# A change to a kernel

A Trainium2 kernel in raw Bass. Each change is traced through the code before it is run; then its result is given, and at the end why.

## The inputs

The reference program's inputs, by name, type and shape:

~~~text
L0_attn_x: float32 [2, 2048, 256]
L0_attn_Wq_w: float32 [256, 256]
L0_attn_Wq_b: float32 [256]
L0_attn_Wk_w: float32 [256, 256]
L0_attn_Wk_b: float32 [256]
L0_attn_Wv_w: float32 [256, 256]
L0_attn_Wv_b: float32 [256]
L0_attn_convq_w: float32 [256, 256, 3]
L0_attn_convq_b: float32 [256]
L0_attn_convk_w: float32 [256, 256, 3]
L0_attn_convk_b: float32 [256]
L0_attn_qproj_w: float32 [256, 512]
L0_attn_qproj_b: float32 [256]
L0_attn_kproj_w: float32 [256, 512]
L0_attn_kproj_b: float32 [256]
L0_attn_tau1_w: float32 [512, 1, 3]
L0_attn_tau1_b: float32 [512]
L0_attn_tau2_w: float32 [16, 512, 1]
L0_attn_tau2_b: float32 [16]
L0_attn_del1_w: float32 [512, 1, 3]
L0_attn_del1_b: float32 [512]
L0_attn_del2_w: float32 [16, 512, 1]
L0_attn_del2_b: float32 [16]
L0_attn_out_w: float32 [256, 256]
L0_attn_out_b: float32 [256]
L0_ffn_weight: float32 [256, 256]
L0_ffn_bias: float32 [256]
L0_ffn_delta_w: float32 [256, 8]
L0_ffn_delta_act: float32 [1]
~~~

## The kernel

This version passes the check below. Parts that the changes do not touch are left out, as marked.

~~~python
from contextlib import ExitStack
import concourse.bass as bass
from concourse import mybir
F32 = mybir.dt.float32
I32 = mybir.dt.int32
F32R = mybir.dt.float32r
BF16 = mybir.dt.bfloat16
ALU = mybir.AluOpType
ACT = mybir.ActivationFunctionType
AX = mybir.AxisListType
P = 128
NB, L, D = 2, 2048, 256
H, DK = 16, 16
CT = D // P
TAPS = 3
LP = L + TAPS - 1
CH = 512
NQ = L // CH
NCHUNK = NB * NQ
TT = CH // P
HG = 4
NG = NB * H // HG
NIT = NG * NQ
KT = L // P
HALF = P // 2
HH = HG // 2
K_PARTS = (0, 0, 1)
Q_PARTS = (0, 1, 0)
TERMS = len(K_PARTS)
ROW_AUG = TERMS * DK
ROW_MAX = ROW_AUG + 2
K_S = ROW_MAX
K_ST = ROW_MAX + 2
VW = DK + 1
ZW = 64
BLOCK = 32
NBLK = D // BLOCK
EPS = 1e-5
TINY = 1e-30
LN2 = 0.6931471805599453
EXPONENT = 0x7F800000
THREE = ((0, 0), (0, 1), (1, 0))
GROUP_DMAS = 2 * (2 * TERMS + 1)
def chain(eng, sem, base=0):
    count = [0]
    def link(instruction):
        count[0] += 1
        instruction.then_inc(sem, 1)
        eng.wait_ge(sem, base + count[0])
    link.count = count
    return link
def high(eng, part, x):
    return eng.tensor_copy(part, x)
def low(eng, part, x, high_part):
    return eng.tensor_tensor(part, x, high_part.bitcast(F32), ALU.subtract)
def quantise(nc, link, v, x, n, work, scratch, small, factor):
    p2, sc, rs = small
    blocks = lambda t: t.rearrange("p n (k e) -> p (n k) e", e=BLOCK)
    wide = lambda t: t.unsqueeze(2).broadcast_to([P, n * NBLK, BLOCK])
    link(nc.vector.tensor_reduce(p2, blocks(x), AX.X, ALU.max, apply_absolute_value=True))
    link(nc.vector.tensor_scalar(p2, p2, TINY, None, ALU.max))
    link(nc.vector.tensor_scalar(p2.bitcast(I32), p2.bitcast(I32), EXPONENT, None, ALU.bitwise_and))
    if factor.shape[-1] == 1:
        link(nc.vector.tensor_scalar(sc, p2, 0.25, factor, ALU.mult, ALU.mult))
    else:
        link(nc.vector.scalar_tensor_tensor(sc, p2, 0.25, factor, ALU.mult, ALU.mult))
    link(nc.vector.reciprocal(rs, sc))
    link(nc.vector.tensor_tensor(blocks(work), blocks(x), wide(rs), ALU.mult))
    link(nc.vector.tensor_scalar(work, work, 6.0, -6.0, ALU.min, ALU.max))
    link(nc.vector.tensor_scalar(scratch.bitcast(I32), work.bitcast(I32), EXPONENT, None, ALU.bitwise_and))
    link(nc.vector.tensor_scalar(scratch, scratch, 1.0, 0.75 * 2.0**23, ALU.max, ALU.mult))
    link(nc.vector.tensor_tensor(work, work, scratch, ALU.add))
    link(nc.vector.tensor_tensor(work, work, scratch, ALU.subtract))
    return nc.vector.tensor_tensor(blocks(v), blocks(work), wide(sc), ALU.mult)
def layer_kernel(nc, t, out):
    dram = lambda name, shape, dt: nc.dram_tensor(name, shape, dt, kind="Internal").ap()
# ... lines 77 to 83 left out
    with ExitStack() as top:
        def sb(ctx, name, shape, dt=F32):
            return ctx.enter_context(nc.sbuf_tensor(name, shape, dt))
        def sem(name):
            return top.enter_context(nc.semaphore(name))
        ps = top.enter_context(nc.psum_tensor("ps", [P, 8, CH], F32))
        k_set = sb(top, "k_set", [P, 2, HH, L], F32R)
        q_set = sb(top, "q_set", [P, 2, HH, L], F32R)
        v_all = sb(top, "v_all", [P, NB * KT, H, VW])
        ident_f = sb(top, "ident_f", [P, P])
# ... lines 94 to 98 left out
        dve_chain = sem("dve_chain")
        def group_load(eng, g, done, cols=slice(0, L)):
            b, h0 = g // (H // HG), g % (H // HG) * HG
            for n in range(GROUP_DMAS):
                half, r = n // (GROUP_DMAS // 2), n % (GROUP_DMAS // 2)
                heads = slice(h0 + HH * half, h0 + HH * (half + 1))
                base = HALF * half
                if r < 2 * TERMS:
                    dst, src, parts = (k_set, k_parts, K_PARTS) if r < TERMS else (q_set, q_parts, Q_PARTS)
                    r %= TERMS
                    eng.dma_start(dst[base + DK * r:base + DK * (r + 1), g % 2, :, cols].bitcast(F32),
                                  src[parts[r], b, heads, :, cols].rearrange("h d l -> d h l")).then_inc(done, 16)
                else:
                    eng.dma_start(k_set[base + ROW_AUG:base + ROW_AUG + 2, g % 2, :, cols].bitcast(F32),
                                  delta_parts[:, b, heads, cols]).then_inc(done, 16)
        loads_of = lambda groups: 16 * GROUP_DMAS * (NQ + groups - 1)
        UNITS = HH * TT * NQ
        LEAD = 12
        DEFER = 3
        items = []
        for j in range(NIT):
            for u in range(UNITS):
                items.append((j, u))
                if u == DEFER - 1 and j > 0:
                    items.append((j - 1, "rows"))
        items.append((NIT - 1, "rows"))
        rows_at = {j: s for s, (j, u) in enumerate(items) if u == "rows"}
        lead_in = items.index((1, LEAD))
        PER = UNITS + 1
        SLOTS = 2 * KT
        s_bank = lambda s: 4 + 2 * (s % 2)
        mx = sb(top, "mx", [P, 2, 2, HH, TT, NQ])
        s_full, s_free = sem("s_full"), sem("s_free")
        nm_ready, group_loaded = sem("nm_ready"), sem("group_loaded")
        def rows_of(half, count):
            return slice(HALF * half, HALF * half + count)
        def s_unit(pe, s):
            j, u = items[s]
            if s >= 2:
                pe.wait_ge(s_free, s - 1)
            g, lo = j // NQ, j % NQ * CH
            if u == 0 and j % NQ == 0:
                pe.wait_ge(group_loaded, loads_of(g + 1))
            qt, jh, kc = u // (HH * NQ), u // NQ % HH, u % NQ
            for half in range(2):
                r = rows_of(half, K_S)
                last = nc.tensor.matmul(ps[:, s_bank(s) + half, :], q_set[r, g % 2, jh, lo + qt * P:lo + (qt + 1) * P],
                                        k_set[r, g % 2, jh, kc * CH:(kc + 1) * CH], start=True, stop=True)
            last.then_inc(s_full, 1)
        def max_unit(dve, s):
            j, u = items[s]
            dve.wait_ge(s_full, s + 1)
            qt, jh, kc = u // (HH * NQ), u // NQ % HH, u % NQ
            b0 = s_bank(s)
            nc.vector.tensor_reduce(mx[:, j % 2, :, jh, qt, kc], ps[:, b0:b0 + 2, :], AX.X, ALU.max).then_inc(s_free, 1)
        early = top.enter_context(ExitStack())
        x_c = sb(early, "x_c", [P, 2, CT, CH + TAPS - 1])
        x_p = sb(early, "x_p", [P, 2, 2, CT, CH + TAPS - 1], F32R)
        m_p = sb(early, "m_p", [P, 2, 2, CT, TAPS, D], F32R)
        wv_t = sb(early, "wv_t", [P, CT, D])
        wv_p = sb(early, "wv_p", [P, 2, CT, D], F32R)
        side_bias = sb(early, "side_bias", [P, 2, CT, 3])
        dw_w = sb(early, "dw_w", [P, 2, CT, 2, TAPS])
        dw_b = sb(early, "dw_b", [P, 2, CT, 2])
        pw_w = sb(early, "pw_w", [P, 2, CT * 2, H])
        pw_b = sb(early, "pw_b", [48, 1])
        w_in = sb(early, "w_in", [P, 2, CT, D])
        biases = sb(early, "biases", [P, 3, 2, CT])
        da = sb(early, "da", [P, 1])
        hid = sb(early, "hid", [P, 2, CT, 2, CH])
        qx = sb(early, "qx", [P, CT, CH])
        k_sp = sb(early, "k_sp", [P, CT, 2, CH], F32R)
        q_sp = sb(early, "q_sp", [P, CT, 2, CH], F32R)
        td = sb(early, "td", [48, CH])
        d_sp = sb(early, "d_sp", [48, 2, CH], F32R)
        tau_r = sb(early, "tau_r", [P, CT, CH])
        b_in, b_conv, b_proj = (biases[:, k] for k in range(3))
        v_flat = v_all[:].rearrange("p n h w -> p (n h w)")
        W_CONV, W_PROJ = 2 * CT * TAPS * D, 2 * 2 * CT * D
        conv = v_flat[:, 0:W_CONV].rearrange("p (s m t c) -> p s m t c", s=2, m=CT, t=TAPS)
        proj = v_flat[:, W_CONV:W_CONV + W_PROJ].rearrange("p (s m o) -> p s m o", s=2, m=2 * CT)
# ... lines 180 to 195 left out
        v_full, v_evac = sem("v_full"), sem("v_evac")
        k_stored, q_stored = sem("k_stored"), sem("q_stored")
        d_stored, tau_stored, tau_loaded = sem("d_stored"), sem("tau_stored"), sem("tau_loaded")
        N_DW = 8
        V_BANK, TD_BANK = 2, 3
        COMBOS = [(k, c, r) for c in range(CT) for r in range(2) for k in range(2)]
        PRE_STEP = {4: (0, 0, 0, 0, 0, 0, 2), 5: (0, 0, 1, 1, 1, 1, 1), 6: (0, 0, 1, 1, 1, 1, 1), 7: (2, 2, 2, 2, 2, 2, 4)}
        pre_at, PRE = {}, 0
        for n, counts in PRE_STEP.items():
            for place, count in enumerate(counts):
                pre_at[n, place] = range(PRE, PRE + count)
                PRE += count
        def edges(n):
            q = n % NQ
            cols = [(0, slice(1 if q == 0 else 0, CH - 1 if q == NQ - 1 else CH))]
            if q == 0:
                cols.append((1, slice(0, 1)))
            if q == NQ - 1:
                cols.append((2, slice(CH - 1, CH)))
            return cols
        def x_load(eng, n):
            b, lo = n // NQ, n % NQ * CH
            eng.dma_start(x_c[:, n % 2], t["x_t"][:, :, b, lo:lo + CH + TAPS - 1].rearrange("c p l -> p c l")).then_inc(x_loaded[n % 2], 16)
        with nc.Block() as block:
            @block.sync
            def _(sp):
                def store_parts(dst, src, n, o, done):
                    b, lo = n // NQ, n % NQ * CH
                    sp.dma_start(dst[:, b, 2 * HG * o:2 * HG * (o + 1), :, lo:lo + CH].rearrange("t h d l -> (h d) t l"),
                                 src[:, o].bitcast(F32)).then_inc(done, 16)
                for s in (1, 0):
                    side = "qk"[s]
                    sp.dma_start(proj[:, s, CT:], t[f"proj{side}"].rearrange("(a p) o -> p a o", p=P)[:, CT:]).then_inc(w_loaded[s], 16)
                    sp.dma_start(conv[:, s], t[f"conv{side}"].rearrange("(a p) t c -> p a t c", p=P)).then_inc(w_loaded[s], 16)
                    sp.dma_start(proj[:, s, :CT], t[f"proj{side}"].rearrange("(a p) o -> p a o", p=P)[:, :CT]).then_inc(w_in_loaded, 16)
                    sp.dma_start(w_in[:, s], t[f"w{side}"].rearrange("(a p) i -> p a i", p=P)).then_inc(w_in_loaded, 16)
                sp.dma_start(biases[:], t["biases"]).then_inc(w_in_loaded, 16)
                x_load(sp, 0)
                sp.dma_start(wv_t[:], t["wv"].rearrange("(a p) o -> p a o", p=P)).then_inc(wv_loaded, 16)
                sp.dma_start(bv_bc[:], t["bv"].partition_broadcast(P)).then_inc(wv_loaded, 16)
                x_load(sp, 1)
                for n in range(NCHUNK):
                    b, lo = n // NQ, n % NQ * CH
                    if n + 2 < NCHUNK:
                        sp.wait_ge(conv_done, 8 * n + 8)
                        sp.wait_ge(x_ready, n + 1)
                        x_load(sp, n + 2)
                    sp.wait_ge(td_ready, n + 1)
                    sp.dma_start(tau_rows[b, :, lo:lo + CH], td[0:H, :]).then_inc(tau_stored, 16)
                    sp.wait_ge(tau_stored, 16 * (n + 1))
                    if n > 0:
                        sp.wait_ge(q_evac, CT * n)
                    for o in range(CT):
                        src = tau_rows[b, 2 * HG * o:2 * HG * (o + 1), lo:lo + CH].unsqueeze(1).broadcast_to([2 * HG, DK, CH])
                        sp.dma_start(tau_r[:, o], src).then_inc(tau_loaded, 16)
                    if 0 < n <= NQ:
                        sp.wait_ge(k_stored, 16 * CT * n)
                        sp.wait_ge(q_stored, 16 * CT * n)
                        sp.wait_ge(d_stored, 16 * n)
                        group_load(sp, 0, group_loaded, slice((n - 1) * CH, n * CH))
                    for o in range(CT):
                        sp.wait_ge(k_split, CT * n + o + 1)
                        store_parts(k_parts, k_sp, n, o, k_stored)
                    sp.wait_ge(d_split, n + 1)
                    sp.dma_start(delta_parts[:, b, :, lo:lo + CH].rearrange("t h l -> h t l"), d_sp[32:32 + H].bitcast(F32)).then_inc(d_stored, 16)
                    for o in range(CT):
                        sp.wait_ge(q_split, CT * n + o + 1)
                        store_parts(q_parts, q_sp, n, o, q_stored)
                sp.wait_ge(k_stored, 16 * CT * NCHUNK)
                sp.wait_ge(q_stored, 16 * CT * NCHUNK)
                sp.wait_ge(d_stored, 16 * NCHUNK)
                sp.wait_ge(group_loaded, loads_of(1))
            @block.gpsimd
            def _(pool):
                nc.gpsimd.memset(ident_f[:], 0.0).then_inc(ident_ready, 1)
                nc.gpsimd.memset(eps_col[:], EPS).then_inc(ident_ready, 1)
                pool.wait_ge(ident_ready, 2)
                nc.gpsimd.affine_select(out=ident_f[:], in_=ident_f[:], compare_op=ALU.not_equal, fill=1.0, base=0,
                                        pattern=[[-1, P]], channel_multiplier=1).then_inc(ident_ready, 1)
                for n, ones in enumerate((k_set[:].bitcast(F32), q_set[:].bitcast(F32), v_all[:, :, :, DK:VW])):
                    if n == 2:
                        pool.wait_ge(beta_full, 2)
                    nc.gpsimd.memset(ones, 1.0).then_inc(ones_set, 1)
                    pool.wait_ge(ones_set, n + 1)
            @block.scalar
            def _(act):
                act.dma_start(fd[:], t["ffn_dw"].rearrange("(a p) k -> p a k", p=P)).then_inc(fd_loaded, 16)
                act.dma_start(da[:], t["ffn_da"].partition_broadcast(P)).then_inc(fd_loaded, 16)
                for k, name in enumerate(("tau", "del")):
                    act.dma_start(dw_w[:, k], t[f"{name}1w"].rearrange("(a p) r t -> p a r t", p=P)).then_inc(dw_loaded, 16)
                    act.dma_start(dw_b[:, k], t[f"{name}1b"].rearrange("(a p) r -> p a r", p=P)).then_inc(dw_loaded, 16)
# ... lines 287 to 305 left out
                def gelu(n):
                    for j, (k, c, r) in enumerate(COMBOS):
                        act.wait_ge(conv_done, 8 * n + j + 1)
                        nc.scalar.activation(hid[:, k, c, r], hid[:, k, c, r], ACT.Gelu).then_inc(gelu_done, 1)
                def k_highs(n, o):
                    act.wait_ge(k_full, CT * n + o + 1)
                    if n > 0:
                        act.wait_ge(k_stored, 16 * CT * n)
                    for which, cols in edges(n):
                        last = nc.scalar.activation(k_sp[:, o, 0, cols], ps[:, o, cols], ACT.Identity, bias=side_bias[:, 1, o, which:which + 1])
# ... lines 316 to 323 left out
                for n in range(NCHUNK):
# ... lines 325 to 328 left out
                    nc.scalar.activation(td[0:H, :], ps[0:H, TD_BANK, :], ACT.Sigmoid, bias=pw_b[0:H, :])
                    nc.scalar.activation(td[32:32 + H, :], ps[32:32 + H, TD_BANK, :], ACT.Sigmoid, bias=pw_b[32:32 + H, :]).then_inc(td_ready, 1)
                    if n + 1 < NCHUNK:
                        middle(n + 1, range(4))
# ... lines 333 to 339 left out
                    if n > 0:
                        act.wait_ge(d_stored, 16 * n)
                    nc.scalar.activation(d_sp[32:32 + H, 0], td[32:32 + H, :], ACT.Copy).then_inc(d_high, 1)
                    if n + 1 < NCHUNK:
                        split_high(n + 1)
                        gelu(n + 1)
                    for o in range(CT):
                        act.wait_ge(q_evac, CT * n + o + 1)
                        if n > 0:
                            act.wait_ge(q_stored, 16 * CT * n)
                        nc.scalar.activation(q_sp[:, o, 0], qx[:, o], ACT.Copy).then_inc(q_high, 1)
            @block.vector
            def _(dve):
                def tap(n, which, js):
                    for j in js:
                        k, c, r = COMBOS[j]
                        y_ = hid[:, k, c, r]
                        dve.wait_ge(mid_ready if which == 0 else tap_done, 8 * n + j + 1)
                        nc.vector.scalar_tensor_tensor(y_, x_c[:, n % 2, c, which:which + CH], dw_w[:, k, c, r, which:which + 1], y_, ALU.mult, ALU.add
                                                       ).then_inc(tap_done if which == 0 else conv_done, 1)
                def split_low(n):
                    dve.wait_ge(x_high, n + 1)
                    low(nc.vector, x_p[:, n % 2, 1], x_c[:, n % 2], x_p[:, n % 2, 0]).then_inc(x_ready, 1)
                def k_lows(n, o):
                    dve.wait_ge(k_high, CT * n + o + 1)
                    for which, cols in edges(n):
                        last = nc.vector.scalar_tensor_tensor(k_sp[:, o, 1, cols], ps[:, o, cols], side_bias[:, 1, o, which:which + 1],
                                                              k_sp[:, o, 0, cols].bitcast(F32), ALU.add, ALU.subtract)
                    last.then_inc(k_split, 1)
# ... lines 369 to 384 left out
                def q_lows(n, o):
                    dve.wait_ge(q_high, CT * n + o + 1)
                    low(nc.vector, q_sp[:, o, 1], qx[:, o], q_sp[:, o, 0]).then_inc(q_split, 1)
                def m_split(s, order):
                    for t_ in range(TAPS):
# ... lines 390 to 392 left out
                        if s == 0:
                            high(nc.vector, parts[0], src).then_inc(m_out, 1)
                            dve.wait_ge(m_out, 2 * n + 1)
                            low(nc.vector, parts[1], src, parts[0]).then_inc(m_out, 1)
                        else:
                            nc.vector.tensor_scalar(parts[0], src, DK ** -0.5, None, ALU.mult).then_inc(m_out, 1)
# ... lines 399 to 427 left out
                dve.wait_ge(wv_loaded, 32)
                high(nc.vector, wv_p[:, 0], wv_t[:]).then_inc(wv_high, 1)
                dve.wait_ge(wv_high, 1)
                low(nc.vector, wv_p[:, 1], wv_t[:], wv_p[:, 0]).then_inc(wv_ready, 1)
                dve.wait_ge(dw_loaded, 16 * N_DW)
                tap(0, 0, range(8))
                m_split(0, 1)
                side_bias_of(1, 0)
                tap(0, 2, range(8))
                for o in range(CT):
                    k_lows(0, o)
                def pre_max(n, place):
                    for s in pre_at.get((n, place), ()):
                        max_unit(dve, s)
                for n in range(NCHUNK):
                    more = n + 1 < NCHUNK
                    if n == 0:
                        v_bias(n, 0)
                    if more:
                        tap(n + 1, 0, range(4))
                    pre_max(n, 0)
# ... lines 449 to 467 left out
                    dve.wait_ge(d_high, n + 1)
                    low(nc.vector, d_sp[32:32 + H, 1], td[32:32 + H], d_sp[32:32 + H, 0]).then_inc(d_split, 1)
                    q_scale(n, 0)
                    pre_max(n, 5)
# ... lines 472 to 476 left out
            def _(pe):
# ... lines 478 to 495 left out
                def beta(s, order):
                    for o in range(CT):
                        cols = slice(P * o, P * (o + 1))
                        for k in range(TAPS):
                            group = [(d_t[:, s, c, k, cols], b_in[:, s, c:c + 1]) for c in range(CT)]
                            if k == 1:
                                group += [(proj[:, s, CT + m, cols], b_conv[:, s, m:m + 1]) for m in range(CT)]
                            for n, (w, v) in enumerate(group):
                                last = nc.tensor.matmul(ps[:, 6 + order, o * 3 + k:o * 3 + k + 1], w, v, start=(n == 0), stop=(n == len(group) - 1))
                    last.then_inc(beta_full, 1)
# ... lines 506 to 521 left out
                def pointwise(n):
                    if n > 0:
                        pe.wait_ge(td_ready, n)
                    for j, (k, c, r) in enumerate(COMBOS):
                        pe.wait_ge(gelu_done, 8 * n + j + 1)
                        last = nc.tensor.matmul(ps[32 * k:32 * k + H, TD_BANK, :], pw_w[:, k, 2 * c + r, :], hid[:, k, c, r, :],
                                                start=(j < 2), stop=(j >= 6))
                    last.then_inc(td_full, 1)
                def pre_scores(n, place):
                    for s in pre_at.get((n, place), ()):
                        s_unit(pe, s)
                beta(1, 0)
                pe.wait_ge(m_out, 2 * TAPS)
                for n in range(NCHUNK):
                    pe.wait_ge(x_ready, n + 1)
                    for o in range(CT):
                        if n > 0:
# ... lines 539 to 582 left out
        A_INC = 16 * (HG + CT)
        Z_SETS = ((0, NQ), (NQ, NCHUNK - 1), (NCHUNK - 1, NCHUNK))
        z_set_of = lambda n: next(k for k, (lo, hi) in enumerate(Z_SETS) if lo <= n < hi)
        def z_load(sp, k):
            for n in range(*Z_SETS[k]):
                sp.dma_start(z[:, n], z_rows[n].rearrange("g h (s e) -> (g h s) e", e=ZW)).then_inc(z_loaded[k], 16)
        def z_reciprocal(dve, k):
            lo, hi = Z_SETS[k]
            dve.wait_ge(z_loaded[k], 16 * (hi - lo))
            nc.vector.reciprocal(rz[:, lo:hi], z[:, lo:hi]).then_inc(z_ready, 1)
        def z_store(sp, k):
            sp.wait_ge(z_ready, k + 1)
            for n in range(*Z_SETS[k]):
                sp.dma_start(rz_rows[n].rearrange("g h (s e) -> (g h s) e", e=ZW), rz[:, n]).then_inc(z_stored[k], 16)
        def chunk_load(sp, n):
            p, k = n % 2, z_set_of(n)
            sp.dma_start(x_in[:, p], t["x"][n * CH:(n + 1) * CH, :].rearrange("(a p) d -> p a d", p=P)).then_inc(x_in_loaded[p], 16)
            for g in range(HG):
                i = n // NQ * (HG * NQ) + g * NQ + n % NQ
                half = slice(64 * (g % 2), 64 * (g % 2) + 64)
                src = att[i].rearrange("(h r) q -> h r q", h=HG)[:, 0:DK, :]
                sp.dma_start(a_t[p][half, g // 2, :], src).then_inc(a_loaded[p], 16)
            sp.wait_ge(z_stored[k], 16 * (Z_SETS[k][1] - Z_SETS[k][0]))
            for c in range(CT):
                src = rz_rows[n, 2 * c:2 * (c + 1)].rearrange("g h q -> (g h) q").unsqueeze(1).broadcast_to([2 * HG, DK, CH])
                sp.dma_start(r_t[p][:, c, :], src).then_inc(a_loaded[p], 16)
        with ExitStack() as s3:
# ... lines 610 to 634 left out
            F_BANK = 0
            w_quant = o_sb[:, 0, 0:CT]
            AHEAD = 2
            E_BUFS = 4
            ST_BUFS = 3
            v_grp = sb(s3, "v_grp", [P, KT, HG, 32])
            e = sb(s3, "e", [P, E_BUFS, HG * CH])
            cut = xq[:, 0, 0:2]
            cut_f = work[:, 0:2]
            ev = sb(s3, "ev", [P, CH])
            nm = sb(s3, "nm", [P, HG * TT])
            nm_pad = sb(s3, "nm_pad", [P, P], F32R)
            nm_parts = nm_pad[:, 0:2 * HG * TT].rearrange("p (h t q) -> p h t q", h=HG, t=2)
            nm_rows = sb(s3, "nm_rows", [2 * HG * TT, P], F32R)
            st_full = sem("st_full")
            e_ready = sem("e_ready")
            pv_done = sem("pv_done")
            v_ready = sem("v_ready")
            v_zero = sem("v_zero")
            att_evac = sem("att_evac")
            att_stored = sem("att_stored")
            nm_max, nm_high = sem("nm_max"), sem("nm_high")
            pad_zero = sem("pad_zero")
            rows_set = sem("rows_set")
            ROWS_INC = 16 * HG
            TILES = KT * HG
            Z_AT = NIT // NB
            PVW = CH // 2
            st_bank = lambda n: 1 + n % ST_BUFS
            def rows_store(sp, j):
                sp.wait_ge(s_free, rows_at[j] + 1)
                g, lo = j // NQ, j % NQ * CH
                for h in range(HG):
                    row = HALF * (h // HH) + ROW_MAX
                    sp.dma_start(q_set[row:row + 2, g % 2, h % HH, lo:lo + CH].bitcast(F32).rearrange("t (a l) -> t a l", a=TT),
                                 nm_rows[h * 2 * TT:(h + 1) * 2 * TT, :].bitcast(F32)).then_inc(rows_set, 16)
            with nc.Block() as block:
                @block.tensor
                def _(pe):
                    def s_item(s):
                        j, u = items[s]
                        if u != "rows":
                            s_unit(pe, s)
                            return
                        pe.wait_ge(s_free, s - 1)
                        pe.wait_ge(nm_ready, j + 1)
                        nc.tensor.transpose(ps[:, s_bank(s), 0:P], nm_pad[:].bitcast(F32), ident_f[:]).then_inc(s_full, 1)
                    def st(x, jh):
                        i, kt = x // KT, x % KT
                        g, lo = i // NQ, i % NQ * CH
                        if kt == 0 and jh == 0:
                            pe.wait_ge(rows_set, ROWS_INC * (i + 1))
                        for half in range(2):
                            n = HG * x + HH * jh + half
                            if n >= ST_BUFS:
                                pe.wait_ge(e_ready, n - ST_BUFS + 1)
                            r = rows_of(half, K_ST)
                            nc.tensor.matmul(ps[:, st_bank(n), :], k_set[r, g % 2, jh, kt * P:(kt + 1) * P],
                                             q_set[r, g % 2, jh, lo:lo + CH], start=True, stop=True).then_inc(st_full, 1)
                    def pv_half(i, kt, part):
                        x = KT * i + kt
                        if part == 0:
                            if kt == 0 and i > 0:
                                pe.wait_ge(att_evac, i)
                            if i % NQ == 0 and kt % 4 == 0:
                                pe.wait_ge(v_ready, 4 * (i // NQ) + kt // 4 + 1)
                            pe.wait_ge(e_ready, HG * (x + 1))
                        for h in range(HG):
                            last = nc.tensor.matmul(ps[32 * h:32 * (h + 1), 0, PVW * part:PVW * (part + 1)], v_grp[:, kt, h, :],
# ... lines 704 to 707 left out
                    def ffn_weights():
                        pe.wait_ge(fq_ready, 1)
                        pe.wait_ge(s_free, len(items))
                        for c in range(CT):
                            for o in range(CT):
# ... lines 713 to 795 left out
                def _(act):
                    def norm(k, n, bank0, dst, done):
                        p = n % 2
                        act.wait_ge(mean[k], n + 1)
                        nc.scalar.activation(std[:, k, p], mv[:, k, p, :, 1], ACT.Sqrt, bias=eps_col[:]).then_inc(root[k], 1)
                        act.wait_ge(affine[k], n + 1)
                        if k == 0 and n >= 2:
                            act.wait_ge(f_full, 2 * n - 2)
                        for a in range(TT):
                            last = nc.scalar.activation(dst[:, a], tok(bank0, a), ACT.Identity, scale=rstd[:, k, p, a:a + 1], bias=shift[:, k, p, a:a + 1])
                        last.then_inc(done, 1)
                    def finish(n):
                        if n >= 2:
                            act.wait_ge(out_stored[n % 2], 16 * (n // 2))
                        norm(1, n, F_BANK, o_sb[:, n % 2], out_ready)
                    def evacuate(i):
                        act.wait_ge(pv_done, KT * (i + 1))
                        if i > 0:
                            act.wait_ge(att_stored, 32 * i)
                        nc.scalar.activation(ev[:], ps[:, 0, :], ACT.Copy).then_inc(att_evac, 1)
                    for x in range(NIT * KT):
                        i, kt = x // KT, x % KT
                        if x >= E_BUFS:
                            act.wait_ge(pv_done, x - E_BUFS + 1)
                        for jh in range(HH):
                            for half in range(2):
                                n = HG * x + HH * jh + half
                                h = HH * half + jh
                                act.wait_ge(st_full, n + 1)
                                nc.scalar.activation(e[:, x % E_BUFS, h * CH:(h + 1) * CH], ps[:, st_bank(n), :], ACT.Exp).then_inc(e_ready, 1)
                            if i > 0 and kt == AHEAD - 1 and jh == 0:
                                evacuate(i - 1)
                        if x == NIT * KT - 6:
                            norm(0, 0, o_bank(0), y[:, 0], y_ready)
                    evacuate(NIT - 1)
                    norm(0, 1, o_bank(1), y[:, 1], y_ready)
                    for n in range(NCHUNK):
                        for k in range(2):
                            act.wait_ge(t_full, n + 1)
                            if n >= 2:
                                act.wait_ge(f_full, 2 * n - 2)
                            nc.scalar.activation(xq_t[:, n % 2, 2 * k:2 * k + 2].rearrange("p a c q -> p (a c q)"),
                                                 ps[:, t_bank(n), :].bitcast(BF16)[:, 2 * k * D:2 * (k + 1) * D], ACT.Copy).then_inc(t_evac, 1)
                        if n >= 1:
                            finish(n - 1)
                        if n + 2 < NCHUNK:
                            norm(0, n + 2, o_bank(n), y[:, n % 2], y_ready)
                    finish(NCHUNK - 1)
                @block.vector
                def _(dve):
                    nc.vector.memset(nm_pad[:].bitcast(F32), 0.0).then_inc(pad_zero, 1)
                    for s, (j, u) in enumerate(items):
                        if s < PRE:
                            continue
                        if u == "rows":
                            dve.wait_ge(s_full, s + 1)
                            if j > 0:
                                dve.wait_ge(rows_set, j * ROWS_INC)
                            nc.vector.tensor_copy(nm_rows[:], ps[0:2 * HG * TT, s_bank(s), 0:P]).then_inc(s_free, 1)
                            continue
                        if (j, u) == (Z_AT + 3, 0):
                            z_reciprocal(dve, 0)
                        if u == 0 and j >= 2:
                            dve.wait_ge(nm_max, j - 1)
                        max_unit(dve, s)
                        if u == UNITS - 1:
                            dve.wait_ge(s_free, s + 1)
                            if j > 0:
                                dve.wait_ge(nm_ready, j)
                            nc.vector.tensor_reduce(nm[:], mx[:, j % 2].rearrange("p a j q c -> p (a j q) c"), AX.X, ALU.max, negate=True).then_inc(nm_max, 1)
                    dve.wait_ge(ffn_loaded, 16 * 4)
                    link = chain(dve, chain_w)
                    quantise(nc, link, w_quant, fw[:], CT, work[:, 0:CT], scr[:, 0:CT], [m[:, 0:CT * NBLK] for m in small],
                             fd[:].rearrange("p a k -> p (a k)")).then_inc(fq_ready, 1)
                    dve.wait_ge(fd_exp, 2)
                    dve.wait_ge(ft_full, 1)
                    link(nc.vector.tensor_scalar(fw[:], ps[:, 7, :].rearrange("p (i o) -> p i o", i=CT), act_factor[:], 0.25, ALU.mult, ALU.mult))
                    link(high(nc.vector, fw_p[:, 0], fw[:]))
                    low(nc.vector, fw_p[:, 1], fw[:], fw_p[:, 0]).then_inc(fw_ready, 1)
                    def moments(k, n, full, bank0):
                        p = n % 2
# ... lines 877 to 931 left out
                    for n in range(NCHUNK - 2, NCHUNK):
                        moments(1, n, f_full, F_BANK)
                        scale_shift(1, n)
                @block.gpsimd
                def _(pool):
                    def refill(g, c):
                        b, h0 = g // (H // HG), g % (H // HG) * HG
                        nc.gpsimd.tensor_copy(v_grp[:, 4 * c:4 * (c + 1), :, 0:VW],
                                              v_all[:, b * KT + 4 * c:b * KT + 4 * (c + 1), h0:h0 + HG, :]).then_inc(v_ready, 1)
                    def split_max(j):
                        pool.wait_ge(nm_max, j + 1)
                        if j > 0:
                            pool.wait_ge(s_full, rows_at[j - 1] + 1)
                        cols = nm[:].rearrange("p (h q) -> p h q", h=HG)
                        high(nc.gpsimd, nm_parts[:, :, 0], cols).then_inc(nm_high, 1)
                        pool.wait_ge(nm_high, j + 1)
                        low(nc.gpsimd, nm_parts[:, :, 1], cols, nm_parts[:, :, 0]).then_inc(nm_ready, 1)
                    def biases():
                        pool.wait_ge(ffn_loaded, 16 * 4)
                        link = chain(pool, bias_cut)
                        link(nc.gpsimd.memset(bias3[:], 0.0))
                        link(nc.gpsimd.memset(ones3[:], 0.0))
                        link(nc.gpsimd.tensor_copy(ident_b[:], ident_f[:]))
                        for k, row in enumerate((0, 32, 64)):
                            link(nc.gpsimd.memset(ones3[row:row + 1], 1.0))
                            for r in range(2):
                                link(nc.gpsimd.tensor_copy(bias3[row:row + 1, :, r], bias_in[row:row + 1]))
                            if k < 2:
                                link(nc.gpsimd.tensor_copy(cut[:], bias_in[:]))
                                link(nc.gpsimd.tensor_copy(cut_f[:], cut[:]))
                                link(nc.gpsimd.tensor_tensor(bias_in[:], bias_in[:], cut_f[:], ALU.subtract))
                        pool.sem_inc(bias_ready, 1)
                    def normalise(n):
                        p = n % 2
                        pool.wait_ge(a_loaded[p], A_INC * (n // 2 + 1))
                        nc.gpsimd.tensor_tensor(a_t[p], a_t[p], r_t[p], ALU.mult).then_inc(a_norm, 1)
                    nc.gpsimd.memset(v_grp[:], 0.0).then_inc(v_zero, 1)
                    pool.wait_ge(v_zero, 1)
                    for c in range(4):
                        refill(0, c)
                    pool.wait_ge(pad_zero, 1)
                    split_max(0)
                    biases()
                    for i in range(NIT):
                        g = i // NQ
                        for c in range(4):
                            if c == 2 and i + 1 < NIT:
                                split_max(i + 1)
                            if i % NQ == NQ - 1 and i + 1 < NIT:
                                pool.wait_ge(pv_done, KT * i + 4 * (c + 1))
                                refill(g + 1, c)
                    for n in range(NCHUNK):
                        normalise(n)
                @block.sync
                def _(sp):
                    def att_store(i):
                        sp.wait_ge(att_evac, i + 1)
                        sp.dma_start(att[i], ev[:]).then_inc(att_stored, 16)
                        n, g = i // (HG * NQ) * NQ + i % NQ, i // NQ % HG
                        sp.dma_start(z_rows[n, g], ev[DK:P:2 * DK, :]).then_inc(att_stored, 16)
                    def out_store(n):
                        sp.wait_ge(out_ready, n + 1)
                        sp.dma_start(out[n * CH:(n + 1) * CH, :].rearrange("(a p) d -> p a d", p=P), o_sb[:, n % 2]).then_inc(out_stored[n % 2], 16)
                    def next_load(n):
                        sp.wait_ge(o_full, 2 * n - 2)
                        chunk_load(sp, n)
                    sp.dma_start(fw[:], t["ffn_w"].rearrange("(a p) i -> p a i", p=P)).then_inc(ffn_loaded, 16)
                    sp.dma_start(wo_t[:], t["wo"].rearrange("(a p) o -> p a o", p=P)).then_inc(ffn_loaded, 16)
                    for k, name in enumerate(("bo", "bf")):
                        sp.dma_start(bias_in[:, k], t[name].partition_broadcast(P)).then_inc(ffn_loaded, 16)
                    rows_store(sp, 0)
                    for i in range(NIT):
                        g = i // NQ
                        if i % NQ == 0 and g < NG - 1:
                            sp.wait_ge(st_full, TILES * i)
                            group_load(sp, g + 1, group_loaded)
                        if i > 0:
                            att_store(i - 1)
                        if i == Z_AT:
                            sp.wait_ge(att_stored, 32 * i)
                            z_load(sp, 0)
                        if i == Z_AT + 4:
                            z_store(sp, 0)
                        if i == Z_AT + 6:
                            sp.wait_ge(v_ready, 4 * NG // NB)
                            for n in range(2):
                                chunk_load(sp, n)
                        if i + 1 < NIT:
                            rows_store(sp, i + 1)
                    sp.wait_ge(att_stored, 32 * (NIT - 1))
                    z_load(sp, 1)
                    next_load(2)
                    z_store(sp, 1)
                    next_load(3)
                    att_store(NIT - 1)
                    sp.wait_ge(att_stored, 32 * NIT)
                    z_load(sp, 2)
                    next_load(4)
                    next_load(5)
                    next_load(6)
                    out_store(0)
                    z_store(sp, 2)
                    next_load(7)
                    for n in range(1, NCHUNK):
                        out_store(n)
                    for p in range(2):
                        sp.wait_ge(out_stored[p], 16 * (NCHUNK // 2))
                    sp.wait_ge(rows_set, ROWS_INC * NIT)
                    sp.wait_ge(group_loaded, loads_of(NG))
def kernel(**inputs):
    import numpy as np
# ... lines 1043 to 1064 left out
    t = {k[3:]: nc.dram_tensor(k, v.shape, mybir.dt.from_np(v.dtype), kind="ExternalInput").ap() for k, v in arrays.items()}
    out = nc.dram_tensor("out", (NB * L, D), F32, kind="ExternalOutput").ap()
# ... lines 1067 to 1070 left out
~~~

## The check

Each version is built for the chip and then run in the instruction-level simulator with its race detector on. The run must end, and the outputs must be finite and agree with the reference within bounds. A version can fail by a data race, a semaphore race, a deadlock, NaN or inf, wrong values, a read of memory that it has not written, or a refusal by the build. The simulator fills memory that was never written with NaN and refuses most reads of bytes that still belong to an earlier tile.

## Change 1, to the kernel above

~~~diff
--- before.py
+++ after.py
@@ -127,19 +127,31 @@
         PER = UNITS + 1
         SLOTS = 2 * KT
         s_bank = lambda s: 4 + 2 * (s % 2)
+        nm = sb(top, "nm", [P, HG * TT])
+        nm_pad = sb(top, "nm_pad", [P, P], F32R)
+        nm_parts = nm_pad[:, 0:2 * HG * TT].rearrange("p (h t q) -> p h t q", h=HG, t=2)
+        nm_rows = sb(top, "nm_rows", [2 * HG * TT, P], F32R)
+        nm_max, nm_high, pad_zero, rows_set = sem("nm_max"), sem("nm_high"), sem("pad_zero"), sem("rows_set")
+        ROWS_INC = 16 * HG
         mx = sb(top, "mx", [P, 2, 2, HH, TT, NQ])
         s_full, s_free = sem("s_full"), sem("s_free")
         nm_ready, group_loaded = sem("nm_ready"), sem("group_loaded")
         def rows_of(half, count):
             return slice(HALF * half, HALF * half + count)
+        def place_of(j, u):
+            if j == 0:
+                return u % (HH * TT) // HH, u % HH, u // (HH * TT)
+            return u // (HH * NQ), u // NQ % HH, u % NQ
         def s_unit(pe, s):
             j, u = items[s]
             if s >= 2:
                 pe.wait_ge(s_free, s - 1)
             g, lo = j // NQ, j % NQ * CH
-            if u == 0 and j % NQ == 0:
+            qt, jh, kc = place_of(j, u)
+            if j == 0 and (qt, jh) == (0, 0):
+                pe.wait_ge(group_loaded, 16 * GROUP_DMAS * (kc + 1))
+            if u == 0 and j % NQ == 0 and j > 0:
                 pe.wait_ge(group_loaded, loads_of(g + 1))
-            qt, jh, kc = u // (HH * NQ), u // NQ % HH, u % NQ
             for half in range(2):
                 r = rows_of(half, K_S)
                 last = nc.tensor.matmul(ps[:, s_bank(s) + half, :], q_set[r, g % 2, jh, lo + qt * P:lo + (qt + 1) * P],
@@ -148,10 +160,46 @@
         def max_unit(dve, s):
             j, u = items[s]
             dve.wait_ge(s_full, s + 1)
-            qt, jh, kc = u // (HH * NQ), u // NQ % HH, u % NQ
+            qt, jh, kc = place_of(j, u)
             b0 = s_bank(s)
             nc.vector.tensor_reduce(mx[:, j % 2, :, jh, qt, kc], ps[:, b0:b0 + 2, :], AX.X, ALU.max).then_inc(s_free, 1)
+        def rows_turn(pe, s):
+            j, u = items[s]
+            pe.wait_ge(s_free, s - 1)
+            pe.wait_ge(nm_ready, j + 1)
+            nc.tensor.transpose(ps[:, s_bank(s), 0:P], nm_pad[:].bitcast(F32), ident_f[:]).then_inc(s_full, 1)
+        def rows_copy(dve, s):
+            j, u = items[s]
+            dve.wait_ge(s_full, s + 1)
+            if j > 0:
+                dve.wait_ge(rows_set, j * ROWS_INC)
+            nc.vector.tensor_copy(nm_rows[:], ps[0:2 * HG * TT, s_bank(s), 0:P]).then_inc(s_free, 1)
+        def row_maxima(dve, s):
+            j, u = items[s]
+            dve.wait_ge(s_free, s + 1)
+            if j > 0:
+                dve.wait_ge(nm_ready, j)
+            nc.vector.tensor_reduce(nm[:], mx[:, j % 2].rearrange("p a j q c -> p (a j q) c"), AX.X, ALU.max, negate=True).then_inc(nm_max, 1)
+        def split_max(pool, j):
+            pool.wait_ge(nm_max, j + 1)
+            if j > 0:
+                pool.wait_ge(s_full, rows_at[j - 1] + 1)
+            cols = nm[:].rearrange("p (h q) -> p h q", h=HG)
+            high(nc.gpsimd, nm_parts[:, :, 0], cols).then_inc(nm_high, 1)
+            pool.wait_ge(nm_high, j + 1)
+            low(nc.gpsimd, nm_parts[:, :, 1], cols, nm_parts[:, :, 0]).then_inc(nm_ready, 1)
+        def rows_store(sp, j):
+            sp.wait_ge(s_free, rows_at[j] + 1)
+            g, lo = j // NQ, j % NQ * CH
+            for h in range(HG):
+                row = HALF * (h // HH) + ROW_MAX
+                sp.dma_start(q_set[row:row + 2, g % 2, h % HH, lo:lo + CH].bitcast(F32).rearrange("t (a l) -> t a l", a=TT),
+                             nm_rows[h * 2 * TT:(h + 1) * 2 * TT, :].bitcast(F32)).then_inc(rows_set, 16)
         early = top.enter_context(ExitStack())
+        q_sp = sb(early, "q_sp", [P, CT, 2, CH], F32R)
+        k_sp = sb(early, "k_sp", [P, CT, 2, CH], F32R)
+        td = sb(early, "td", [48, CH])
+        d_sp = sb(early, "d_sp", [48, 2, CH], F32R)
         x_c = sb(early, "x_c", [P, 2, CT, CH + TAPS - 1])
         x_p = sb(early, "x_p", [P, 2, 2, CT, CH + TAPS - 1], F32R)
         m_p = sb(early, "m_p", [P, 2, 2, CT, TAPS, D], F32R)
@@ -167,10 +215,6 @@
         da = sb(early, "da", [P, 1])
         hid = sb(early, "hid", [P, 2, CT, 2, CH])
         qx = sb(early, "qx", [P, CT, CH])
-        k_sp = sb(early, "k_sp", [P, CT, 2, CH], F32R)
-        q_sp = sb(early, "q_sp", [P, CT, 2, CH], F32R)
-        td = sb(early, "td", [48, CH])
-        d_sp = sb(early, "d_sp", [48, 2, CH], F32R)
         tau_r = sb(early, "tau_r", [P, CT, CH])
         b_in, b_conv, b_proj = (biases[:, k] for k in range(3))
         v_flat = v_all[:].rearrange("p n h w -> p (n h w)")
@@ -199,7 +243,7 @@
         N_DW = 8
         V_BANK, TD_BANK = 2, 3
         COMBOS = [(k, c, r) for c in range(CT) for r in range(2) for k in range(2)]
-        PRE_STEP = {4: (0, 0, 0, 0, 0, 0, 2), 5: (0, 0, 1, 1, 1, 1, 1), 6: (0, 0, 1, 1, 1, 1, 1), 7: (2, 2, 2, 2, 2, 2, 4)}
+        PRE_STEP = {1: (0, 0, 0, 1, 1, 1, 1), 7: (2, 2, 3, 2, 2, 2, 3)} | {n: (0, 0, 1, 1, 1, 1, 1) for n in range(2, 7)}
         pre_at, PRE = {}, 0
         for n, counts in PRE_STEP.items():
             for place, count in enumerate(counts):
@@ -252,23 +296,24 @@
                         sp.wait_ge(k_stored, 16 * CT * n)
                         sp.wait_ge(q_stored, 16 * CT * n)
                         sp.wait_ge(d_stored, 16 * n)
+                        if n > 1:
+                            sp.wait_ge(group_loaded, 16 * GROUP_DMAS * (n - 1))
                         group_load(sp, 0, group_loaded, slice((n - 1) * CH, n * CH))
                     for o in range(CT):
                         sp.wait_ge(k_split, CT * n + o + 1)
                         store_parts(k_parts, k_sp, n, o, k_stored)
+                    if n == NCHUNK - 1:
+                        rows_store(sp, 0)
                     sp.wait_ge(d_split, n + 1)
                     sp.dma_start(delta_parts[:, b, :, lo:lo + CH].rearrange("t h l -> h t l"), d_sp[32:32 + H].bitcast(F32)).then_inc(d_stored, 16)
                     for o in range(CT):
                         sp.wait_ge(q_split, CT * n + o + 1)
                         store_parts(q_parts, q_sp, n, o, q_stored)
-                sp.wait_ge(k_stored, 16 * CT * NCHUNK)
-                sp.wait_ge(q_stored, 16 * CT * NCHUNK)
-                sp.wait_ge(d_stored, 16 * NCHUNK)
-                sp.wait_ge(group_loaded, loads_of(1))
             @block.gpsimd
             def _(pool):
                 nc.gpsimd.memset(ident_f[:], 0.0).then_inc(ident_ready, 1)
                 nc.gpsimd.memset(eps_col[:], EPS).then_inc(ident_ready, 1)
+                nc.gpsimd.memset(nm_pad[:].bitcast(F32), 0.0).then_inc(pad_zero, 1)
                 pool.wait_ge(ident_ready, 2)
                 nc.gpsimd.affine_select(out=ident_f[:], in_=ident_f[:], compare_op=ALU.not_equal, fill=1.0, base=0,
                                         pattern=[[-1, P]], channel_multiplier=1).then_inc(ident_ready, 1)
@@ -277,6 +322,8 @@
                         pool.wait_ge(beta_full, 2)
                     nc.gpsimd.memset(ones, 1.0).then_inc(ones_set, 1)
                     pool.wait_ge(ones_set, n + 1)
+                pool.wait_ge(pad_zero, 1)
+                split_max(pool, 0)
             @block.scalar
             def _(act):
                 act.dma_start(fd[:], t["ffn_dw"].rearrange("(a p) k -> p a k", p=P)).then_inc(fd_loaded, 16)
@@ -438,7 +485,13 @@
                     k_lows(0, o)
                 def pre_max(n, place):
                     for s in pre_at.get((n, place), ()):
+                        j, u = items[s]
+                        if u == "rows":
+                            rows_copy(dve, s)
+                            continue
                         max_unit(dve, s)
+                        if u == UNITS - 1:
+                            row_maxima(dve, s)
                 for n in range(NCHUNK):
                     more = n + 1 < NCHUNK
                     if n == 0:
@@ -529,7 +582,10 @@
                     last.then_inc(td_full, 1)
                 def pre_scores(n, place):
                     for s in pre_at.get((n, place), ()):
-                        s_unit(pe, s)
+                        if items[s][1] == "rows":
+                            rows_turn(pe, s)
+                        else:
+                            s_unit(pe, s)
                 beta(1, 0)
                 pe.wait_ge(m_out, 2 * TAPS)
                 for n in range(NCHUNK):
@@ -642,10 +698,6 @@
             cut = xq[:, 0, 0:2]
             cut_f = work[:, 0:2]
             ev = sb(s3, "ev", [P, CH])
-            nm = sb(s3, "nm", [P, HG * TT])
-            nm_pad = sb(s3, "nm_pad", [P, P], F32R)
-            nm_parts = nm_pad[:, 0:2 * HG * TT].rearrange("p (h t q) -> p h t q", h=HG, t=2)
-            nm_rows = sb(s3, "nm_rows", [2 * HG * TT, P], F32R)
             st_full = sem("st_full")
             e_ready = sem("e_ready")
             pv_done = sem("pv_done")
@@ -653,32 +705,19 @@
             v_zero = sem("v_zero")
             att_evac = sem("att_evac")
             att_stored = sem("att_stored")
-            nm_max, nm_high = sem("nm_max"), sem("nm_high")
-            pad_zero = sem("pad_zero")
-            rows_set = sem("rows_set")
-            ROWS_INC = 16 * HG
             TILES = KT * HG
             Z_AT = NIT // NB
             PVW = CH // 2
             st_bank = lambda n: 1 + n % ST_BUFS
-            def rows_store(sp, j):
-                sp.wait_ge(s_free, rows_at[j] + 1)
-                g, lo = j // NQ, j % NQ * CH
-                for h in range(HG):
-                    row = HALF * (h // HH) + ROW_MAX
-                    sp.dma_start(q_set[row:row + 2, g % 2, h % HH, lo:lo + CH].bitcast(F32).rearrange("t (a l) -> t a l", a=TT),
-                                 nm_rows[h * 2 * TT:(h + 1) * 2 * TT, :].bitcast(F32)).then_inc(rows_set, 16)
             with nc.Block() as block:
                 @block.tensor
                 def _(pe):
                     def s_item(s):
                         j, u = items[s]
-                        if u != "rows":
+                        if u == "rows":
+                            rows_turn(pe, s)
+                        else:
                             s_unit(pe, s)
-                            return
-                        pe.wait_ge(s_free, s - 1)
-                        pe.wait_ge(nm_ready, j + 1)
-                        nc.tensor.transpose(ps[:, s_bank(s), 0:P], nm_pad[:].bitcast(F32), ident_f[:]).then_inc(s_full, 1)
                     def st(x, jh):
                         i, kt = x // KT, x % KT
                         g, lo = i // NQ, i % NQ * CH
@@ -843,15 +882,11 @@
                     finish(NCHUNK - 1)
                 @block.vector
                 def _(dve):
-                    nc.vector.memset(nm_pad[:].bitcast(F32), 0.0).then_inc(pad_zero, 1)
                     for s, (j, u) in enumerate(items):
                         if s < PRE:
                             continue
                         if u == "rows":
-                            dve.wait_ge(s_full, s + 1)
-                            if j > 0:
-                                dve.wait_ge(rows_set, j * ROWS_INC)
-                            nc.vector.tensor_copy(nm_rows[:], ps[0:2 * HG * TT, s_bank(s), 0:P]).then_inc(s_free, 1)
+                            rows_copy(dve, s)
                             continue
                         if (j, u) == (Z_AT + 3, 0):
                             z_reciprocal(dve, 0)
@@ -859,10 +894,7 @@
                             dve.wait_ge(nm_max, j - 1)
                         max_unit(dve, s)
                         if u == UNITS - 1:
-                            dve.wait_ge(s_free, s + 1)
-                            if j > 0:
-                                dve.wait_ge(nm_ready, j)
-                            nc.vector.tensor_reduce(nm[:], mx[:, j % 2].rearrange("p a j q c -> p (a j q) c"), AX.X, ALU.max, negate=True).then_inc(nm_max, 1)
+                            row_maxima(dve, s)
                     dve.wait_ge(ffn_loaded, 16 * 4)
                     link = chain(dve, chain_w)
                     quantise(nc, link, w_quant, fw[:], CT, work[:, 0:CT], scr[:, 0:CT], [m[:, 0:CT * NBLK] for m in small],
@@ -938,14 +970,6 @@
                         b, h0 = g // (H // HG), g % (H // HG) * HG
                         nc.gpsimd.tensor_copy(v_grp[:, 4 * c:4 * (c + 1), :, 0:VW],
                                               v_all[:, b * KT + 4 * c:b * KT + 4 * (c + 1), h0:h0 + HG, :]).then_inc(v_ready, 1)
-                    def split_max(j):
-                        pool.wait_ge(nm_max, j + 1)
-                        if j > 0:
-                            pool.wait_ge(s_full, rows_at[j - 1] + 1)
-                        cols = nm[:].rearrange("p (h q) -> p h q", h=HG)
-                        high(nc.gpsimd, nm_parts[:, :, 0], cols).then_inc(nm_high, 1)
-                        pool.wait_ge(nm_high, j + 1)
-                        low(nc.gpsimd, nm_parts[:, :, 1], cols, nm_parts[:, :, 0]).then_inc(nm_ready, 1)
                     def biases():
                         pool.wait_ge(ffn_loaded, 16 * 4)
                         link = chain(pool, bias_cut)
@@ -969,14 +993,12 @@
                     pool.wait_ge(v_zero, 1)
                     for c in range(4):
                         refill(0, c)
-                    pool.wait_ge(pad_zero, 1)
-                    split_max(0)
                     biases()
                     for i in range(NIT):
                         g = i // NQ
                         for c in range(4):
                             if c == 2 and i + 1 < NIT:
-                                split_max(i + 1)
+                                split_max(pool, i + 1)
                             if i % NQ == NQ - 1 and i + 1 < NIT:
                                 pool.wait_ge(pv_done, KT * i + 4 * (c + 1))
                                 refill(g + 1, c)
@@ -995,11 +1017,13 @@
                     def next_load(n):
                         sp.wait_ge(o_full, 2 * n - 2)
                         chunk_load(sp, n)
+                    sp.wait_ge(k_stored, 16 * CT * NCHUNK)
+                    sp.wait_ge(q_stored, 16 * CT * NCHUNK)
+                    sp.wait_ge(d_stored, 16 * NCHUNK)
                     sp.dma_start(fw[:], t["ffn_w"].rearrange("(a p) i -> p a i", p=P)).then_inc(ffn_loaded, 16)
                     sp.dma_start(wo_t[:], t["wo"].rearrange("(a p) o -> p a o", p=P)).then_inc(ffn_loaded, 16)
                     for k, name in enumerate(("bo", "bf")):
                         sp.dma_start(bias_in[:, k], t[name].partition_broadcast(P)).then_inc(ffn_loaded, 16)
-                    rows_store(sp, 0)
                     for i in range(NIT):
                         g = i // NQ
                         if i % NQ == 0 and g < NG - 1:
~~~

### Trace

**Step 1. The hunks in order.**
- `nm`, `nm_pad`, `nm_parts` and `nm_rows` move from `s3` to `top`; `nm_max, nm_high, pad_zero, rows_set` are declared earlier.
- `place_of` reorders the units of j = 0. `s_unit` gets a `group_loaded` wait per key chunk.
- `rows_turn`, `rows_copy`, `row_maxima`, `split_max` and `rows_store` become shared helpers.
- `q_sp, k_sp, td, d_sp` move to the front of `early`.
- `PRE_STEP` is new.
- The sync block waits before group 0's loads 2 to 4, stores the rows of j = 0 at n = 7, and loses four closing waits. Three reappear at the head of the later sync block.
- Pool clears `nm_pad` and runs `split_max(pool, 0)` in the first block. Vector and tensor handle "rows" items in the first block.
- The later block loses those instructions.

**Step 2. Item numbers.** UNITS = 2·4·4 = 32. Items 0..31 are j = 0, 32..34 are (1,0..2), 35 is (0,"rows"), and 36..44 are (1,3..11). The new PRE is 4 + 5·5 + 16 = 45. `lead_in = items.index((1, LEAD))` is also 45, so the pre-scores end exactly where the lead-in ended. n=1 has items 0..3, n=2 has 4..8, n=3 has 9..13, n=4 has 14..18, n=5 has 19..23, n=6 has 24..28 and n=7 has 29..44. By place, n=7 runs 29-30, 31-32, 33-35, 36-37, 38-39, 40-41, 42-44.

**Step 3. `place_of`.** For j = 0, u = 0 gives (0,0,0), u = 1 gives (0,1,0), u = 7 gives (3,1,0), u = 8 gives (0,0,1) and u = 31 gives (3,1,3). All 32 triples occur once, so every cell of `mx[:, 0]` is written before `row_maxima`. Producer and consumer call the same function.

**Step 4. Is each key chunk loaded before it is read?** (qt, jh) == (0,0) falls at s = 0, 8, 16, 24, with waits 224, 448, 672, 896 (GROUP_DMAS = 14). 896 equals `loads_of(1)`, so PE takes over the removed closing wait. Could increments of two loads mix at 224? `sp.wait_ge(group_loaded, 16 * GROUP_DMAS * (n - 1))` runs before load n, so each threshold is reached only by whole loads. Group 1's load in the later block comes after sp's wait for `s_free` 36 inside `rows_store(sp, 0)`. That lies behind PE's wait for 896, so it cannot mix either. Queries for j = 0 are columns 0..511, inside load 1.

**Step 5. Can the wait at n = 1 hang?** Item 0 is at place 3 of n = 1. Load 1 is issued by sp at n = 1 after `td_ready` 2, the tau round trip, `q_evac` 2 and chunk 0's stores. `td_ready` 2 needs `pointwise(1)` on PE. The PE loop's order around place 3 is left out. `gelu(n + 1)` runs on the scalar queue in iteration n, so pointwise's inputs are ready early, and the sigmoids stand near the head of that queue's iteration. This suggests pointwise comes before place 3, but no printed line proves it. Later chunks are easier: s = 8 stands at the last place of n = 2, s = 16 at n = 4 with load 3 issued at n = 3, and s = 24 at n = 6 with load 4 issued at n = 4.

**Step 6. PSUM banks at n = 1.** Item 1 writes banks 6 and 7, which `beta` also uses. `q_stored` 32 must precede load 1, and chunk 0's queries use the side bias taken from those banks, so PE's wait appears to lie behind that reading (the body of `side_bias_of` is left out). Chunk work shown uses banks 0 to 3.

**Step 7. The row maxima in the first block.** At s = 31 the vector queue waits for `s_free` 32, its own count after that max, then writes `nm` and increments `nm_max`. Pool has passed `pad_zero` and the three memsets; `split_max` sets `nm_ready` to 1. PE at s = 35 waits for `s_free` 34, so item 33's reads of banks 6 and 7 are done, then transposes into bank 6. The vector queue waits for `s_full` 36 and copies. Item 37, next in bank 6, needs `s_free` 36, so it follows the copy.

**Step 8. Does PE see `ident_f` finished?** The old transpose followed the block boundary. Pool's `affine_select` increments `ident_ready` to 3, and no printed PE line waits for that. `nm_ready` comes from a later Pool instruction. The Trainium skill's GPSIMD page says that an instruction completes only when all eight cores are done, and that a core starts N+1 after its own share of N. So completion of `low` implies completion of `affine_select`. The padding zeros are covered by `pool.wait_ge(pad_zero, 1)`.

**Step 9. Cycle through sp at n = 7.** `rows_store(sp, 0)` holds sp until `s_free` 36. What sp would issue after it is the delta and query stores of n = 7. The scalar queue waits there only for `d_stored` 16·7 and `q_stored` 32·7, met by stores of n = 6. x loads and tau of n = 7 are already issued. Nothing printed before item 35 needs sp again. Place 2 now holds three items, and the third needs max 33 from the same place. Whether the vector queue needs later PE work before its place 2 sits in left-out lines and stays open.

**Step 10. `rows_store` against other accesses.** It writes partitions 50..51 and 114..115 of slot 0. `s_unit` reads K_S = 50 rows, 0..49 and 64..113, so they are disjoint. The ones memset lies behind `nm_ready`. `nm_rows` is now in `top`, so the DMA may outlive the block; the next copy waits `rows_set` j·64, and `st` waits `ROWS_INC * (i + 1)`.

**Step 11. Stores still reading when `early` closes.** `q_sp`, `k_sp` and `d_sp` may be read by DMAs after the block ends, since the closing waits went. They now occupy the first 8192 + 8192 + 2048 + 4096 = 22528 bytes of `early` with `td`. Who writes there first? sp waits for all three counts before its first load. Vector's `quantise` and Pool's `biases` follow `ffn_loaded`, hence sp. Unordered early writers are the memset and refill of `v_grp` and the scalar queue's `e`. Both are allocated after `o_sb`, `xq`, `work` and the left-out tensors; `o_sb` alone has 2·4·256·4 = 8192 bytes. `x_in` and `y` plausibly fill the rest, though their place is left out. `td`'s tau read was waited for.

**Step 12. Space.** Printed `top`: 32768 + 32768 + 34816 + 512 + 512 = 101376, plus 64 + 512 + 512 = 102464. Printed `early` is about 107336. The sum is 209800 against about 212,800, leaving about 3,000 bytes for left-out tensors such as `bv_bc` (1024), `fd` and `eps_col`. It fits on what is printed. In `s3` the move is neutral.

**Step 13. Later block.** `split_max(pool, 1)` waits `s_full` 36, already met. `row_maxima` for j = 1 waits `nm_ready` 1. Items start at 45, and the `u == 0` waits begin at j = 2. All agree.

**Step 14. Weighing.** No certain fault was found. Ranked first among the possible ones is a hang at place 3 of n = 1 or place 2 of n = 7, then an overlay race with the last stores. The riskiest new access is the reuse of the `q_sp` bytes, closed for sp's successors by `sp.wait_ge(q_stored, 16 * CT * NCHUNK)`. The forecast is a pass.

Verdict before the run: it passes the check (chance of passing: 75 in 100).

### Result

The version deadlocked.

~~~text
DeadlockException: Deadlock detected!
simulate(): machine quiescent with 62 timeline(s) still parked — deadlock:
  core 0 I-151: parked on SemWait { wait: SyncWait { sync_type: semaphore, id: 139, ant_name: Some("d_split"), wait_mode: sem_ge_imm, wait_value: Some(3), wait_reg: None }, receive_overhead_ns: 0 }
  core 0 I-1751: parked on SemWait { wait: SyncWait { sync_type: semaphore, id: 109, ant_name: Some("s_free"), wait_mode: sem_ge_imm, wait_value: Some(19), wait_reg: None }, receive_overhead_ns: 29 }
~~~

## Trying a fix

Of 62 parked timelines the message prints two: sp waits for `d_split` 3, in chunk n = 2, and one waits for `s_free` 19, which `s_unit` asks for at s = 20. The numbering loop follows `PRE_STEP.items()`, in insertion order. The new literal inserts 1 and 7 before the merge adds 2 to 6, so n = 1 gets items 0..3, n = 7 gets 4..19 and n = 2 starts at 20. By then vector has done four maxima, so `s_free` is 4; it stops at `s_full` 21, likely before the low half that raises `d_split` to 3. Step 2 assumed ascending chunks. The repair must number items in execution order; the `PRE_STEP` line alone caused this, and no other printed table is merged so.

~~~diff
--- before.py
+++ after.py
@@ -244,5 +244,5 @@
         V_BANK, TD_BANK = 2, 3
         COMBOS = [(k, c, r) for c in range(CT) for r in range(2) for k in range(2)]
-        PRE_STEP = {1: (0, 0, 0, 1, 1, 1, 1), 7: (2, 2, 3, 2, 2, 2, 3)} | {n: (0, 0, 1, 1, 1, 1, 1) for n in range(2, 7)}
+        PRE_STEP = {1: (0, 0, 0, 1, 1, 1, 1)} | {n: (0, 0, 1, 1, 1, 1, 1) for n in range(2, 7)} | {7: (2, 2, 3, 2, 2, 2, 3)}
         pre_at, PRE = {}, 0
         for n, counts in PRE_STEP.items():
~~~

Numbering becomes 0..3, then 4..28 over n = 2 to 6, then 29..44, so each `s_free` count that a score unit waits for comes from an earlier place or its own. PRE stays 45 and no space changes. PE passed the waits of n = 1 in the failed run. Still untested are the three items at place 2 of n = 7 and the reuse of `early` bytes under the last stores; both rest partly on left-out lines. A pass is more likely than not. Chance of passing: 77 in 100.

The patched version passed the check.

The pass confirms that the patched key order removes the deadlock, in the simulator only, as the patched version was not run on a chip. The patch cures the fault: it adds no wait and gives up no part of the change. One hunk was tried, so it is tested alone. The try's account of the Vector queue before `d_split` rests partly on left-out lines, as its "likely" says. No other place to mend shows.

## Why change 1 failed

The deciding rule comes from the code and from Python's dict order: `PRE` runs on from one key to the next, and a dict union appends the right operand's new keys after the left's. Before the change the literal listed 4, 5, 6, 7, in the order of the chunk loop. A chip would hang too (not run): the Trainium skill's page on debugging hangs lists unsatisfiable semaphore waits as a cause.

The trace in hindsight. Step 2 went wrong: "n=2 has 4..8 ... and n=7 has 29..44". It numbered the items by ascending n without checking the iteration order of `PRE_STEP.items()`. The total of 45 is the same in either order, so its agreement with `lead_in` proved nothing about the order.

The placements in Step 5 (s = 8 at n = 2, s = 16 at n = 4, s = 24 at n = 6) and the n = 7 argument in Step 9 inherit the mistake. They describe the patched version: in the failing one, items 8 and 16 belong to n = 7 and item 24 to n = 2.

Step 14 did name hangs, at place 3 of n = 1 and place 2 of n = 7, and a race over the last stores. None is the reported one, and the patched version, which keeps those lines, met none in its run.

To carry over. When a schedule's running index is assigned by iterating a dict, whether a literal or a union built with `|`, write out the key order and compare it with the order in which the loop consumes the keys. A correct total does not show a correct order.
